# A change to a kernel

A Trainium2 kernel in Tile for eight cores. Each change is traced through the code before it is run; then its result is given, and at the end why.

## The inputs

From the reference program:

~~~python
kernel_name = 'mk_cond_resid_d1_seqx_r2_696c7f'
~~~

The reference program's inputs, by name, type and shape, before any split over the cores:

~~~text
x: bfloat16 [4, 1024, 512]
cond_256: bfloat16 [4, 128]
L0_cond_Wq: bfloat16 [512, 512]
L0_cond_Wk: bfloat16 [512, 512]
L0_cond_Wv: bfloat16 [512, 512]
L0_cond_Wo: bfloat16 [512, 512]
L0_cond_g1w: bfloat16 [512, 128]
L0_cond_g1b: bfloat16 [512]
L0_cond_b1w: bfloat16 [512, 128]
L0_cond_b1b: bfloat16 [512]
L0_cond_g2w: bfloat16 [512, 128]
L0_cond_g2b: bfloat16 [512]
L0_cond_b2w: bfloat16 [512, 128]
L0_cond_b2b: bfloat16 [512]
L0_cond_gate_w: bfloat16 [2048, 512]
L0_cond_hid_w: bfloat16 [2048, 512]
L0_cond_out_w: bfloat16 [512, 2048]
~~~

## The kernel

This version passes the check below.

~~~python
from contextlib import ExitStack
from itertools import chain
import concourse.bass as bass
from concourse import mybir
from concourse.libnrt import (
    PhysicalAddress,
    get_dma_mask_from_physical,
    logical_to_physical_core_id,
)
from concourse.masks import make_identity
from concourse.kernels.custom_comms.operand import DstId, remote_transfer
BF = mybir.dt.bfloat16
F32 = mybir.dt.float32
ALU = mybir.AluOpType
ACTF = mybir.ActivationFunctionType
ET = mybir.EngineType
P = 128
SC = 32.0 ** -0.5
EPS = 1e-6
REC_LO, REC_HI = 1e-18, 1e18
I32 = mybir.dt.int32
SLOTS = (0, 1, 4, 5, 2, 3, 6, 7)
def input_shard_spec():
    eight = ("core_a", "core_b", "hbm")
    return {
        "x": (("core_a", "core_b"), None, None),
        "cond_256": (("core_a", "core_b"), None),
        "L0_cond_Wq": ("hbm", None),
        "L0_cond_Wk": ("hbm", None),
        "L0_cond_Wv": ("hbm", None),
        "L0_cond_gate_w": (eight, None),
        "L0_cond_hid_w": (eight, None),
        "L0_cond_out_w": (None, eight),
    }
def phys(arm, rank):
    base = arm.logical - arm.logical % 8
    return logical_to_physical_core_id(base + rank, arm.node_id_4, trn_type="TRN2")
def route(arm, rank):
    dst = phys(arm, rank)
    return PhysicalAddress.from_phys(dst, node_id=arm.node_id_4), get_dma_mask_from_physical(arm.pa.phys, dst)
def kernel(tc, ins, outs):
    nc = tc.nc
    W = {k[len("L0_cond_"):]: v for k, v in ins.items() if k.startswith("L0_cond_")}
    x, cond = ins["x"], ins["cond_256"]
    orow = outs[0][:, :, :].rearrange("b (h q) d -> (b h) q d", h=2)
    with ExitStack() as stack:
        stack.enter_context(tc.manual_schedule(engines={ET.PE, ET.Activation, ET.DVE, ET.Pool}))
        cp = stack.enter_context(tc.sbuf_pool(name="const", bufs=1))
        wp = stack.enter_context(tc.sbuf_pool(name="work", bufs=2))
        fb = stack.enter_context(tc.sbuf_pool(name="fb", bufs=1))
        early_ctx = tc.sbuf_pool(name="early", bufs=1)
        ep = early_ctx.__enter__()
        pre_ctx = tc.psum_pool(name="pre", bufs=7)
        pp = pre_ctx.__enter__()
        every = cp.tile([P, 8, 3072], BF, name="every")
        PIECES = [(0, 2, 0, 512), (2, 1, 0, 512), (3, 1, 0, 256), (3, 1, 256, 512)]
        gats = {pc: cp.tile([P, 8, pc[1], pc[3] - pc[2]], BF, name=f"gat{i}") for i, pc in enumerate(PIECES)}
        ofull = [cp.tile([P, 2, 2, 256], BF, name=f"ofull{b}") for b in range(2)]
        mine = ep.tile([P, 3072], BF, name="mine")
        xs = ep.tile([P, 8, 512], BF, name="xs")
        gw = cp.tile([P, 4, 4, P], BF, name="gw")
        gb = cp.tile([P, 4, 4], BF, name="gb")
        tcol = cp.tile([P, 1], BF, name="tcol")
        wq = ep.tile([P, 2, 512], BF, name="wq")
        wk = ep.tile([P, 2, 512], BF, name="wk")
        wv = ep.tile([P, 2, 512], BF, name="wv")
        wg = ep.tile([P, 2, 512], BF, name="wg")
        wh = ep.tile([P, 2, 512], BF, name="wh")
        wd = ep.tile([P, 4, 256], BF, name="wd")
        wo = cp.tile([P, 4, 512], BF, name="wo")
        xo = cp.tile([P, 4, 512], BF, name="xo")
        ld = nc.sync.dma_start
        def xload(a):
            ld(out=xs[:, a:a + 2, :], in_=x[0, a * P:(a + 2) * P, :].rearrange("(t p) d -> p t d", p=P))
        def condload(i, n):
            ld(out=gw[:, i], in_=W[n + "w"].rearrange("(p c) t -> p c t", p=P))
            ld(out=gb[:, i], in_=W[n + "b"].rearrange("(p c) -> p c", p=P))
        def wload(t, n):
            ld(out=t[:], in_=W[n].rearrange("(a p) d -> p a d", p=P))
        xload(0)
        xload(4)
        ld(out=tcol[:], in_=cond[0, :].rearrange("(p o) -> p o", o=1))
        condload(0, "g1")
        condload(1, "b1")
        wload(wk, "Wk")
        wload(wq, "Wq")
        xload(2)
        xload(6)
        wload(wv, "Wv")
        wload(wg, "gate_w")
        wload(wh, "hid_w")
        wload(wd, "out_w")
        wload(wo, "Wo")
        condload(2, "g2")
        condload(3, "b2")
        pid = nc.sync.partition_id()
        own0 = nc.sync.snap((pid % 2) * 512)
        ld(out=xo[:], in_=x[0, bass.ds(own0, 512), :].rearrange("(t p) d -> p t d", p=P))
        ident = cp.tile([P, P], BF, name="ident")
        nhalf = cp.tile([P, 8], F32, name="nhalf")
        warm = cp.tile([P, 1], F32, name="warm")
        hot = cp.tile([P, 512], BF, name="hot")
        nc.vector.memset(hot[:], 0.0)
        vv = cp.tile([P, 8, 8, 33], BF, name="vv")
        nc.vector.memset(warm[:], 0.0)
        nc.scalar.activation(warm[:], warm[:], ACTF.Exp)
        nc.gpsimd.memset(nhalf[:], -0.5)
        make_identity(nc, ident[:])
        nc.gpsimd.memset(vv[:, :, :, 32:33], 1.0)
        ms = cp.tile([P, 8], F32, name="ms")
        rs = cp.tile([P, 8], F32, name="rs")
        xr = ep.tile([P, 8, 512], BF, name="xr")
        xnT = ep.tile([P, 4, 1024], BF, name="xnT")
        gbv = cp.tile([P, 4, 4], F32, name="gbv")
        gT = [cp.tile([P, 8, P], BF, name=f"gT{i}") for i in range(2)]
        wqT = ep.tile([P, 4, 256], BF, name="wqT")
        wkT = ep.tile([P, 4, 256], BF, name="wkT")
        wvT = ep.tile([P, 4, 256], BF, name="wvT")
        woT = cp.tile([P, 4, 512], BF, name="woT")
        qT = cp.tile([P, 2, 1024], BF, name="qT")
        kT = cp.tile([P, 2, 1024], BF, name="kT")
        def rms(ssq, rstd, n):
            v = wp.tile([P, 8], F32, name="rmsv")
            nc.vector.tensor_scalar(v[:, :n], ssq, 1.0 / 512, EPS, ALU.mult, ALU.add)
            nc.gpsimd.tensor_tensor(rstd, v[:, :n], nhalf[:, :n], ALU.pow)
        def sumsq(a):
            junk = wp.tile([P, 512], BF, name="junk")
            nc.scalar.activation(junk[:], xs[:, a], ACTF.Square, accum_out=ms[:, a:a + 1])
            junk = wp.tile([P, 512], BF, name="junkv")
            nc.vector.tensor_tensor_reduce(junk[:], xs[:, a + 1], xs[:, a + 1], 1.0, 0.0, ALU.mult, ALU.add, ms[:, a + 1:a + 2])
            rms(ms[:, a:a + 2], rs[:, a:a + 2], 2)
        def rescale(a):
            for t in (a, a + 1):
                nc.vector.tensor_scalar(xr[:, t], xs[:, t], rs[:, t:t + 1], None, ALU.mult)
        def copy(eng, dst, src):
            (nc.vector.tensor_copy if eng == "v" else nc.scalar.copy)(dst, src)
        def wtrans_group(pool, tag, dst, src, na, b0, per, eng, stride=False):
            pt = pool.tile([P, per, na * P], BF, name=tag)
            for b in range(per):
                for a in range(na):
                    s = src[:, a, b0 + b::4] if stride else src[:, a, (b0 + b) * P:(b0 + b + 1) * P]
                    nc.tensor.transpose(pt[:, b, a * P:(a + 1) * P], s, ident[:])
            copy(eng, dst[:, b0:b0 + per, :], pt[:])
        def cond_trans(pool, tag, i0, eng):
            pt = pool.tile([P, 8, P], BF, name=tag)
            for i in range(2):
                for c in range(4):
                    nc.tensor.transpose(pt[:, i * 4 + c], gw[:, i0 + i, c], ident[:])
            copy(eng, gT[i0 // 2][:], pt[:])
        def cond_mm(pool, tag, i0):
            pv = pool.tile([P, 8], F32, name=tag)
            for j in range(8):
                nc.tensor.matmul(pv[:, j:j + 1], gT[i0 // 2][:, j], tcol[:], start=j == 0, stop=True, skip_group_check=True)
            nc.vector.tensor_tensor(gbv[:, i0:i0 + 2].rearrange("p i c -> p (i c)"), pv[:],
                                    gb[:, i0:i0 + 2].rearrange("p i c -> p (i c)"), ALU.add)
        def affine(c, hb, src, eng):
            dst = xnT[:, c, hb * 512:(hb + 1) * 512]
            if eng == "a":
                nc.scalar.activation(dst, src, ACTF.Identity, bias=gbv[:, 1, c:c + 1], scale=gbv[:, 0, c:c + 1])
            else:
                nc.vector.tensor_scalar(dst, src, gbv[:, 0, c:c + 1], gbv[:, 1, c:c + 1], ALU.mult, ALU.add)
        def proj_mm(ps, w, quad, tb_, c):
            nc.tensor.matmul(ps[:], w[:, c, quad * P:(quad + 1) * P], xnT[:, c, tb_ * 512:(tb_ + 1) * 512], start=c == 0, stop=c == 3)
        def proj(dst, w, quad, tb_, key):
            ps = psm.tile([P, 512], F32, name="mm")
            for c in range(4):
                proj_mm(ps, w, quad, tb_, c)
            nc.vector.tensor_copy(dst[:, quad, tb_ * 512:(tb_ + 1) * 512], ps[:])
            done.add((key, quad, tb_))
            yield 1060
        def vproj(s):
            ps = psm.tile([P, 2, 256], F32, name="mm")
            for i in range(2):
                for c in range(4):
                    nc.tensor.matmul(ps[:, i], xnT[:, c, (s + i) * P:(s + i + 1) * P], wvT[:, c, :], start=c == 0, stop=c == 3)
            nc.vector.tensor_copy(vv[:, s:s + 2, :, 0:32], ps[:].rearrange("p s (h d) -> p s h d", h=8))
            done.update({("v", s), ("v", s + 1)})
            yield 1060
        def run(g):
            for _ in g:
                pass
        done = set()
        hpt = pp.tile([P, 512], F32, name="heat", bufs=1)
        def heat(n):
            for _ in range(n):
                nc.tensor.matmul(hpt[:], hot[:, 0:P], hot[:], start=True, stop=True)
        heat(10)
        sumsq(0)
        sumsq(4)
        rescale(0)
        rescale(4)
        pts = [pp.tile([P, 512], BF, name="pre") for c in range(4)]
        def xt(hs):
            for c in range(4):
                for s in (2 * hs, 2 * hs + 1):
                    nc.tensor.transpose(pts[c][:, s * P:(s + 1) * P], xr[:, SLOTS[s], c::4], ident[:])
        cond_trans(pp, "pre", 0, "a")
        xt(0)
        wtrans_group(pp, "pre", wkT, wk, 2, 0, 4, "a", True)
        xt(1)
        cond_mm(pp, "pre", 0)
        wtrans_group(pp, "pre", wqT, wq, 2, 0, 4, "a", True)
        for c in range(4):
            affine(c, 0, pts[c][:], "v")
        def sq_act(a):
            junk = wp.tile([P, 512], BF, name="junk")
            nc.scalar.activation(junk[:], xs[:, a], ACTF.Square, accum_out=ms[:, a:a + 1])
        def sq_dve(a):
            junk = wp.tile([P, 512], BF, name="junkv")
            nc.vector.tensor_tensor_reduce(junk[:], xs[:, a], xs[:, a], 1.0, 0.0, ALU.mult, ALU.add, ms[:, a:a + 1])
        sq_act(2)
        sq_act(6)
        sq_act(7)
        sq_dve(3)
        rms(ms[:, 2:4], rs[:, 2:4], 2)
        heat(2)
        psk = pp.tile([P, 512], F32, name="pre")
        for c in range(4):
            proj_mm(psk, wkT, 0, 0, c)
            if c < 3:
                heat(1)
        copy("v", kT[:, 0, 0:512], psk[:])
        psq = pp.tile([P, 512], F32, name="pre")
        for c in range(4):
            proj_mm(psq, wqT, 0, 0, c)
        copy("a", qT[:, 0, 0:512], psq[:])
        rms(ms[:, 6:8], rs[:, 6:8], 2)
        rescale(2)
        wtrans_group(pp, "pre", wvT, wv, 2, 0, 4, "v", True)
        rescale(6)
        heat(2)
        done.update({("k", 0, 0), ("q", 0, 0)})
        for gt in gats.values():
            nc.gpsimd.memzero(gt[:])
        pre_ctx.__exit__(None, None, None)
        pss = stack.enter_context(tc.psum_pool(name="ps_s", bufs=2, reuse_waits="tile"))
        psa = stack.enter_context(tc.psum_pool(name="ps_acc", bufs=2, reuse_waits="tile"))
        psm = stack.enter_context(tc.psum_pool(name="ps_mm", bufs=2, reuse_waits="tile"))
        cc = stack.enter_context(tc.collective(
            replica_groups=[list(range(8))],
            shared_outs=[every[:], ofull[0][:], ofull[1][:]] + [gt[:] for gt in gats.values()], sems=7))
        state = {}
        def filler_a():
            pt = [psm.tile([P, 2, 512], BF, name="mm") for _ in range(2)]
            for hc in range(2):
                for c in (2 * hc, 2 * hc + 1):
                    for s in range(4):
                        nc.tensor.transpose(pt[hc][:, c % 2, s * P:(s + 1) * P], xr[:, SLOTS[4 + s], c::4], ident[:])
                for c in (2 * hc, 2 * hc + 1):
                    affine(c, 1, pt[hc][:, c % 2], "v")
                yield 560
            yield from vproj(0)
            yield from proj(kT, wkT, 0, 1, "k")
            yield from vproj(2)
            mv = mine[:].rearrange("p (w k h) -> p w k h", w=3, k=4)
            for dst, src in ((mv[:, 0], wg), (mv[:, 1], wh)):
                wtrans_group(psm, "mm", dst, src, 2, 0, 4, "v", True)
                yield 560
            wtrans_group(psm, "mm", mine[:, 2048:3072].rearrange("p (k h) -> p k h", k=2), wd, 4, 0, 2, "v")
            yield 560
            done.add("mine")
            state["inc"] = cc.remote_dma_broadcast_einops(every[:], mine[:], remote_sem=cc.sems[0], repeat="R p f -> S p R f")
            yield from vproj(4)
            yield from proj(kT, wkT, 1, 0, "k")
            yield from proj(qT, wqT, 1, 0, "q")
            yield from vproj(6)
            yield from proj(kT, wkT, 1, 1, "k")
            for quad in range(2):
                yield from proj(qT, wqT, quad, 1, "q")
            done.add("early")
            for b0 in (0, 2):
                wtrans_group(psm, "mm", woT, wo, 4, b0, 2, "v")
                yield 560
            cond_trans(psm, "mm", 2, "v")
            yield 560
            cond_mm(psm, "mm", 2)
            yield 100
        ob = [cp.tile([P, 4, 256], BF, name=f"ob{b}") for b in range(2)]
        recs = [cp.tile([P, 4, 8], F32, name=f"recs{b}") for b in range(2)]
        cnt = cp.tile([P, 2], BF, name="cnt")
        ones = cp.tile([P, 1], BF, name="ones")
        nc.gpsimd.memset(ones[:], 1.0)
        flag = cp.tile([1, 2], I32, name="flag")
        ms2 = cp.tile([P, 4], F32, name="ms2")
        rs2 = cp.tile([P, 4], F32, name="rs2")
        class Fill:
            def __init__(self):
                self.q = []
                self.debt = 0.0
            def one(self):
                try:
                    return next(self.q[0])
                except StopIteration:
                    self.q.pop(0)
                    return 0
            def step(self, ns):
                self.debt += ns
                while self.q and self.debt > 0:
                    self.debt -= abs(self.one())
                if not self.q:
                    self.debt = 0.0
            def until(self, key):
                while key not in done:
                    self.debt -= self.one()
            def drain(self):
                while self.q:
                    self.one()
        fill = Fill()
        units = [(b, (2 * q, 2 * q + 1), m) for b in range(2) for q in range(2) for m in range(8)]
        Sx, accs = {}, {}
        def emit_qk(u):
            b, ps, m = u
            quad = ps[0] // 2
            fill.until(("q", quad, b))
            fill.until(("k", quad, m // 4))
            S = [pss.tile([P, 2, 512], F32, name="S") for _ in ps]
            for n, p in enumerate(ps):
                for i in range(2):
                    h = 2 * p + i
                    r = slice(32 * (h % 4), 32 * (h % 4) + 32)
                    nc.tensor.matmul(S[n][:, i], kT[r, quad, m * P:(m + 1) * P], qT[r, quad, b * 512:(b + 1) * 512], start=True, stop=True)
            for n, p in enumerate(ps):
                pT = wp.tile([P, 2, 512], BF, name="pT", bufs=8)
                nc.scalar.activation(pT[:], S[n][:], ACTF.Exp, scale=SC)
                Sx[b, p, m] = pT
        def emit_pv(u):
            b, ps, m = u
            fill.until(("v", m))
            for p in ps:
                if m == 0:
                    accs[b, p] = psa.tile([P, 8, 33], F32, name="acc")
                acc = accs[b, p]
                pT = Sx.pop((b, p, m))
                for i in range(2):
                    for t in range(4):
                        k = i * 4 + t
                        nc.tensor.matmul(acc[:, k], pT[:, i, t * P:(t + 1) * P], vv[:, m, 2 * p + i], start=(m == 0 and k == 0), stop=m == 7, skip_group_check=True)
                if m == 7:
                    rec = recs[b][:, p]
                    nc.vector.reciprocal(rec, acc[:, :, 32])
                    dst = ob[b][:, :, p * 64:(p + 1) * 64].rearrange("p t (i d) -> p i t d", i=2)
                    nc.vector.tensor_tensor(
                        dst, acc[:, :, 0:32].rearrange("p (i t) d -> p i t d", i=2),
                        rec.rearrange("p (i t) -> p i t", i=2).unsqueeze(3).to_broadcast([P, 2, 4, 32]), ALU.mult)
        qF = qT[:].rearrange("p a l -> p (a l)")
        kF = kT[:].rearrange("p a l -> p (a l)")
        vF = vv[:].rearrange("p m h d -> p (m h d)")
        oF = [o[:].rearrange("p t d -> p (t d)") for o in ob]
        GENG = mybir.ALL_ENGINES
        def guard_count(b):
            t = wp.tile([P, 32], F32, name="gt")
            r = recs[b][:].rearrange("p a k -> p (a k)")
            nc.vector.tensor_scalar(t[:], r, REC_LO, None, ALU.is_ge)
            nc.vector.scalar_tensor_tensor(t[:], r, REC_HI, t[:], ALU.is_le, ALU.mult, accum_out=cnt[:, b:b + 1])
        def guard_flag(b):
            ps = psm.tile([1, 1], F32, name="mm")
            nc.tensor.matmul(ps[:], cnt[:, b:b + 1], ones[:], start=True, stop=True)
            nc.vector.tensor_copy(flag[:, b:b + 1], ps[:])
        def guard(b):
            v = nc.values_load(flag[:, b:b + 1], engines=GENG, min_val=0, max_val=4096)
            with tc.If(v < 4096, preferred_fallthrough_block=False):
                with tc.For_i(0, 2) as quad:
                    with tc.For_i(0, 4) as t:
                        for j in range(4):
                            r = slice(32 * j, 32 * j + 32)
                            kz = fb.tile([P, 1024], BF, name="kz")
                            nc.vector.memset(kz[:], 0.0)
                            nc.vector.tensor_copy(kz[r, :], kF[r, bass.ds(quad * 1024, 1024)])
                            mx = fb.tile([P, 8], F32, name="fmx")
                            pT = fb.tile([P, 2, 512], BF, name="fp")
                            S = [psm.tile([P, 512], F32, name="mm") for _ in range(2)]
                            for i in range(2):
                                nc.tensor.matmul(S[i][:], qF[:, bass.ds(quad * 1024 + t * P + b * 512, P)],
                                                 kz[:, i * 512:(i + 1) * 512], start=True, stop=True)
                                nc.vector.reduce_max(mx[:, i:i + 1], S[i][:], axis=mybir.AxisListType.X)
                            nc.vector.tensor_tensor(mx[:, 2:3], mx[:, 0:1], mx[:, 1:2], ALU.max)
                            nc.vector.tensor_scalar(mx[:, 3:4], mx[:, 2:3], -SC, None, ALU.mult)
                            for i in range(2):
                                nc.scalar.activation(pT[:, i], S[i][:], ACTF.Exp, bias=mx[:, 3:4], scale=SC, accum_out=mx[:, 4 + i:5 + i])
                            nc.vector.tensor_tensor(mx[:, 6:7], mx[:, 4:5], mx[:, 5:6], ALU.add)
                            nc.vector.reciprocal(mx[:, 7:8], mx[:, 6:7])
                            pt = psm.tile([P, 8, P], BF, name="mm")
                            for m in range(8):
                                nc.tensor.transpose(pt[:, m], pT[:, m // 4, (m % 4) * P:(m % 4 + 1) * P], ident[:])
                            pn = fb.tile([P, 2, 512], BF, name="fn")
                            nc.vector.tensor_copy(pn[:].rearrange("p i q -> p (i q)"), pt[:].rearrange("p m q -> p (m q)"))
                            po = psm.tile([P, 32], F32, name="mm")
                            for m in range(8):
                                nc.tensor.matmul(po[:], pn[:, m // 4, (m % 4) * P:(m % 4 + 1) * P],
                                                 vF[:, bass.ds(quad * 132 + m * 264 + j * 33, 32)], start=m == 0, stop=m == 7)
                            nc.vector.tensor_scalar(oF[b][:, bass.ds(t * 256 + quad * P + j * 32, 32)], po[:], mx[:, 7:8], None, ALU.mult)
        def exchange(b):
            for arm in tc.SwitchCoreId([ET.Pool], n=256):
                s = arm.logical % 2
                tr = []
                for d in range(2):
                    pa, mask = route(arm, arm.logical % 8 - s + d)
                    tr.append(remote_transfer(
                        dst_ids=[DstId(rid=pa.rid, pnc=pa.pnc)], dma_engine_mask=mask & (0xFF00 if d else 0xFF),
                        remote_sem=cc.sems[1 + b].sem, src=ob[b][:, 2 * d:2 * d + 2, :], dst=ofull[b][:, s]))
                cc.remote_dma_fused(tr)
        late = {}
        def mlp(b, ghpool, ghname, wide):
            lp = late["lp"]
            x1, xx = late["x1"], late["xx"]
            yield -3500
            cc.wait_inc(cc.sems[1 + b], 16, acquire=[ofull[b][:]])
            oT = lp.tile([P, 4, 256], BF, name="oT")
            pt = psm.tile([P, 4, 256], BF, name="mm")
            for c in range(4):
                for t in range(2):
                    nc.tensor.transpose(pt[:, c, t * P:(t + 1) * P], ofull[b][:, c // 2, t, (c % 2) * P:(c % 2 + 1) * P], ident[:])
            nc.vector.tensor_copy(oT[:], pt[:])
            yield 560
            yield -900
            xr2 = lp.tile([P, 2, 512], BF, name="xr2")
            for t in range(2):
                ps = psm.tile([P, 512], F32, name="mm")
                for c in range(4):
                    nc.tensor.matmul(ps[:], oT[:, c, t * P:(t + 1) * P], woT[:, c, :], start=c == 0, stop=c == 3)
                g = 2 * b + t
                nc.vector.tensor_tensor(x1[:, g], ps[:], xo[:, g], ALU.add)
                junk = lp.tile([P, 512], BF, name="junk2")
                if wide:
                    nc.scalar.activation(junk[:], x1[:, g], ACTF.Square, accum_out=ms2[:, g:g + 1])
                else:
                    nc.vector.tensor_tensor_reduce(junk[:], x1[:, g], x1[:, g], 1.0, 0.0, ALU.mult, ALU.add, ms2[:, g:g + 1])
                yield 1060
            rms(ms2[:, 2 * b:2 * b + 2], rs2[:, 2 * b:2 * b + 2], 2)
            for t in range(2):
                g = 2 * b + t
                nc.gpsimd.tensor_tensor(xx[:, g], x1[:, g], xo[:, g], ALU.add)
            for t in range(2):
                g = 2 * b + t
                nc.vector.tensor_scalar(xr2[:, t], x1[:, g], rs2[:, g:g + 1], None, ALU.mult)
            yield -3500
            x2T = lp.tile([P, 4, 256], BF, name="x2T")
            pt = psm.tile([P, 4, 256], BF, name="mm")
            for c in range(4):
                for t in range(2):
                    nc.tensor.transpose(pt[:, c, t * P:(t + 1) * P], xr2[:, t, c::4], ident[:])
            for c in range(4):
                nc.vector.tensor_scalar(x2T[:, c], pt[:, c], gbv[:, 2, c:c + 1], gbv[:, 3, c:c + 1], ALU.mult, ALU.add)
            yield 560
            yield -900
            h = lp.tile([P, 16, 256], BF, name="h")
            if b == 0:
                cc.wait_inc(cc.sems[0], state["inc"], acquire=[every[:]])
            h0 = 0
            while h0 < 16:
                n = 2 if "attn" in done and h0 % 2 == 0 else 1
                gh = (pss if "attn" in done else psm).tile([P, 2, n, 256], F32, name="S" if "attn" in done else "mm")
                for wi in range(2):
                    for q in range(n):
                        r, o = (h0 + q) // 2, ((h0 + q) % 2) * P
                        for k in range(4):
                            f = wi * 1024 + k * 256 + o
                            nc.tensor.matmul(gh[:, wi, q], every[:, r, f:f + P], x2T[:, k], start=k == 0, stop=k == 3)
                th = lp.tile([P, n, 256], BF, name="th", bufs=3)
                nc.scalar.activation(th[:], gh[:, 0], ACTF.Tanh, scale=0.5)
                t1 = lp.tile([P, n, 256], F32, name="t1", bufs=3)
                nc.vector.scalar_tensor_tensor(t1[:], th[:], 1.0, gh[:, 0], ALU.add, ALU.mult)
                nc.vector.scalar_tensor_tensor(h[:, h0:h0 + n], t1[:], 0.5, gh[:, 1], ALU.mult, ALU.mult)
                h0 += n
                yield 1070 * n
            done.add(("h", b))
            res = lp.tile([P, 2, 512], BF, name="res")
            pieces = [(0, 0, 512), (1, 0, 256), (1, 256, 512)] if wide else [(0, 0, 512), (1, 0, 512)]
            for t, c0, c1 in pieces:
                ps = psm.tile([P, 512], F32, name="mm")
                for hc in range(16):
                    r, o = hc // 2, 2048 + (hc % 2) * 512
                    nc.tensor.matmul(ps[:, c0:c1], h[:, hc, t * P:(t + 1) * P], every[:, r, o + c0:o + c1], start=hc == 0, stop=hc == 15)
                    yield 0.52 * (c1 - c0)
                nc.vector.tensor_tensor(res[:, t, c0:c1], ps[:, c0:c1], xx[:, 2 * b + t, c0:c1], ALU.add)
                if wide:
                    sem = cc.sems[4 + t + (c0 > 0)]
                    send(2 * b + t, 1, c0, c1, res[:, t:t + 1, c0:c1], sem)
                    recv(2 * b + t, 1, c0, c1, sem)
            if not wide:
                send(0, 2, 0, 512, res[:], cc.sems[3])
        stores = []
        def store(dst, src):
            st = nc.sync.dma_start(out=dst, in_=src)
            for other in stores:
                tc.declare_no_dep(st.ins, other.ins, reason="output stores are disjoint")
            stores.append(st)
        def send(g, n, c0, c1, src, sem):
            for arm in tc.SwitchCoreId([ET.Pool], n=256):
                rank = arm.logical % 8
                if rank:
                    pa, mask = route(arm, 0)
                    cc.remote_dma(gats[g, n, c0, c1][:, rank], src, remote_sem=sem, pid=pa.pnc, routing_id=pa.rid, dma_engine_mask=mask)
            store(orow[0, g * P:(g + n) * P, c0:c1].rearrange("(t p) d -> p t d", p=P), src)
        def recv(g, n, c0, c1, sem):
            for arm in tc.SwitchCoreId([ET.Pool], n=256):
                if arm.logical % 8 == 0:
                    tot = sum(bin(get_dma_mask_from_physical(phys(arm, r), arm.pa.phys)).count("1") for r in range(1, 8))
                    cc.wait_inc(sem, tot, acquire=[gats[g, n, c0, c1][:]])
            for t in range(n):
                store(orow[1:8, (g + t) * P:(g + t + 1) * P, c0:c1].rearrange("r p d -> p r d"), gats[g, n, c0, c1][:, 1:8, t])
        def late_recv():
            recv(0, 2, 0, 512, cc.sems[3])
            yield 0
        LAG = 4
        fill.q.append(filler_a())
        nq = npv = 0
        issued = consumed = clock = 0
        for i in range(len(units) + LAG):
            if i < len(units):
                clock += len(units[i][1])
            else:
                clock += 1
            while nq < len(units) and issued + len(units[nq][1]) <= clock + 1:
                u = units[nq]
                if u == (1, (0, 1), 0):
                    fill.until("early")
                    early_ctx.__exit__(None, None, None)
                    late["lp"] = lp = stack.enter_context(tc.sbuf_pool(name="late", bufs=2, reuse_waits="tile"))
                    late["x1"] = lp.tile([P, 4, 512], F32, name="x1", bufs=1)
                    late["xx"] = lp.tile([P, 4, 512], F32, name="xx", bufs=1)
                emit_qk(u)
                nq += 1
                issued += len(u[1])
            while npv < len(units) and consumed + len(units[npv][1]) <= clock - LAG:
                u = units[npv]
                emit_pv(u)
                npv += 1
                consumed += len(u[1])
                if u == (0, (2, 3), 7):
                    guard_count(0)
                elif u == (1, (0, 1), 0):
                    guard_flag(0)
                elif u == (1, (0, 1), 1):
                    guard(0)
                    exchange(0)
                    fill.q.append(chain(mlp(0, psm, "mm", False), late_recv()))
            if i < 31:
                fill.step(1100 if i == 0 else 1350 if i < 8 else 700 if i < 17 else 1000 if i < 21 else 1600)
        while npv < len(units):
            emit_pv(units[npv])
            npv += 1
        done.add("attn")
        guard_count(1)
        fill.step(2140)
        guard_flag(1)
        fill.step(1600)
        guard(1)
        exchange(1)
        last = mlp(1, pss, "S", True)
        pauses = 0
        for ns in last:
            if ns < 0:
                fill.step(-ns)
                pauses += 1
            if pauses == 4:
                fill.drain()
        fill.drain()
~~~

## The check

Each version is built for the chip and then run in the instruction-level simulator with its race detector on. The run must end, and the outputs must be finite and agree with the reference within bounds. A version can fail by a data race, a semaphore race, a deadlock, NaN or inf, wrong values, a read of memory that it has not written, or a refusal by the build. The simulator fills memory that was never written with NaN and refuses most reads of bytes that still belong to an earlier tile. Tile gives a tile its slot at its first write; tiles of one tag take their slots in the order in which the code first writes them, while other ready work may be reordered; a deadlock over slots is found when the kernel is built.

## Change 1, to the kernel above

~~~diff
--- before.py
+++ after.py
@@ -1,5 +1,4 @@
 from contextlib import ExitStack
-from itertools import chain
 import concourse.bass as bass
 from concourse import mybir
 from concourse.libnrt import (
@@ -161,25 +160,9 @@
                 nc.vector.tensor_scalar(dst, src, gbv[:, 0, c:c + 1], gbv[:, 1, c:c + 1], ALU.mult, ALU.add)
         def proj_mm(ps, w, quad, tb_, c):
             nc.tensor.matmul(ps[:], w[:, c, quad * P:(quad + 1) * P], xnT[:, c, tb_ * 512:(tb_ + 1) * 512], start=c == 0, stop=c == 3)
-        def proj(dst, w, quad, tb_, key):
-            ps = psm.tile([P, 512], F32, name="mm")
-            for c in range(4):
-                proj_mm(ps, w, quad, tb_, c)
-            nc.vector.tensor_copy(dst[:, quad, tb_ * 512:(tb_ + 1) * 512], ps[:])
-            done.add((key, quad, tb_))
-            yield 1060
-        def vproj(s):
-            ps = psm.tile([P, 2, 256], F32, name="mm")
-            for i in range(2):
-                for c in range(4):
-                    nc.tensor.matmul(ps[:, i], xnT[:, c, (s + i) * P:(s + i + 1) * P], wvT[:, c, :], start=c == 0, stop=c == 3)
-            nc.vector.tensor_copy(vv[:, s:s + 2, :, 0:32], ps[:].rearrange("p s (h d) -> p s h d", h=8))
-            done.update({("v", s), ("v", s + 1)})
-            yield 1060
         def run(g):
             for _ in g:
                 pass
-        done = set()
         hpt = pp.tile([P, 512], F32, name="heat", bufs=1)
         def heat(n):
             for _ in range(n):
@@ -229,7 +212,6 @@
         wtrans_group(pp, "pre", wvT, wv, 2, 0, 4, "v", True)
         rescale(6)
         heat(2)
-        done.update({("k", 0, 0), ("q", 0, 0)})
         for gt in gats.values():
             nc.gpsimd.memzero(gt[:])
         pre_ctx.__exit__(None, None, None)
@@ -240,41 +222,6 @@
             replica_groups=[list(range(8))],
             shared_outs=[every[:], ofull[0][:], ofull[1][:]] + [gt[:] for gt in gats.values()], sems=7))
         state = {}
-        def filler_a():
-            pt = [psm.tile([P, 2, 512], BF, name="mm") for _ in range(2)]
-            for hc in range(2):
-                for c in (2 * hc, 2 * hc + 1):
-                    for s in range(4):
-                        nc.tensor.transpose(pt[hc][:, c % 2, s * P:(s + 1) * P], xr[:, SLOTS[4 + s], c::4], ident[:])
-                for c in (2 * hc, 2 * hc + 1):
-                    affine(c, 1, pt[hc][:, c % 2], "v")
-                yield 560
-            yield from vproj(0)
-            yield from proj(kT, wkT, 0, 1, "k")
-            yield from vproj(2)
-            mv = mine[:].rearrange("p (w k h) -> p w k h", w=3, k=4)
-            for dst, src in ((mv[:, 0], wg), (mv[:, 1], wh)):
-                wtrans_group(psm, "mm", dst, src, 2, 0, 4, "v", True)
-                yield 560
-            wtrans_group(psm, "mm", mine[:, 2048:3072].rearrange("p (k h) -> p k h", k=2), wd, 4, 0, 2, "v")
-            yield 560
-            done.add("mine")
-            state["inc"] = cc.remote_dma_broadcast_einops(every[:], mine[:], remote_sem=cc.sems[0], repeat="R p f -> S p R f")
-            yield from vproj(4)
-            yield from proj(kT, wkT, 1, 0, "k")
-            yield from proj(qT, wqT, 1, 0, "q")
-            yield from vproj(6)
-            yield from proj(kT, wkT, 1, 1, "k")
-            for quad in range(2):
-                yield from proj(qT, wqT, quad, 1, "q")
-            done.add("early")
-            for b0 in (0, 2):
-                wtrans_group(psm, "mm", woT, wo, 4, b0, 2, "v")
-                yield 560
-            cond_trans(psm, "mm", 2, "v")
-            yield 560
-            cond_mm(psm, "mm", 2)
-            yield 100
         ob = [cp.tile([P, 4, 256], BF, name=f"ob{b}") for b in range(2)]
         recs = [cp.tile([P, 4, 8], F32, name=f"recs{b}") for b in range(2)]
         cnt = cp.tile([P, 2], BF, name="cnt")
@@ -283,49 +230,115 @@
         flag = cp.tile([1, 2], I32, name="flag")
         ms2 = cp.tile([P, 4], F32, name="ms2")
         rs2 = cp.tile([P, 4], F32, name="rs2")
-        class Fill:
+        SEM = 0.2
+        now = {"pe": 0.0, "act": 0.0, "dve": 0.0, "pool": 0.0}
+        at = {}
+        banks = [0.0, 0.0]
+        nbank = [0]
+        def op(eng, dur, ready=0.0):
+            now[eng] = max(now[eng], ready) + dur
+            return now[eng] + SEM
+        def bank():
+            return banks[nbank[0] % 2]
+        def take(release):
+            banks[nbank[0] % 2] = release
+            nbank[0] += 1
+        def proj(dst, w, quad, tb_, key):
+            yield max(bank(), at["x", tb_]), 1.07
+            ps = psm.tile([P, 512], F32, name="mm")
+            for c in range(4):
+                proj_mm(ps, w, quad, tb_, c)
+            nc.vector.tensor_copy(dst[:, quad, tb_ * 512:(tb_ + 1) * 512], ps[:])
+            at[key, quad, tb_] = op("dve", 0.6, op("pe", 1.07, max(bank(), at["x", tb_])))
+            take(at[key, quad, tb_])
+        def vproj(s):
+            yield max(bank(), at["x", s // 4]), 1.07
+            ps = psm.tile([P, 2, 256], F32, name="mm")
+            for i in range(2):
+                for c in range(4):
+                    nc.tensor.matmul(ps[:, i], xnT[:, c, (s + i) * P:(s + i + 1) * P], wvT[:, c, :], start=c == 0, stop=c == 3)
+            nc.vector.tensor_copy(vv[:, s:s + 2, :, 0:32], ps[:].rearrange("p s (h d) -> p s h d", h=8))
+            at["v", s] = at["v", s + 1] = op("dve", 0.6, op("pe", 1.07, max(bank(), at["x", s // 4])))
+            take(at["v", s])
+        def wtrans(dst, src, na, b0, per, stride):
+            yield bank(), 0.56
+            wtrans_group(psm, "mm", dst, src, na, b0, per, "v", stride)
+            take(op("dve", 0.6, op("pe", 0.56, bank())))
+        def filler_a():
+            for hc in range(2):
+                yield max(bank(), at["xr"]), 0.56
+                pt = psm.tile([P, 2, 512], BF, name="mm")
+                for c in (2 * hc, 2 * hc + 1):
+                    for s in range(4):
+                        nc.tensor.transpose(pt[:, c % 2, s * P:(s + 1) * P], xr[:, SLOTS[4 + s], c::4], ident[:])
+                e = op("pe", 0.56, max(bank(), at["xr"]))
+                for c in (2 * hc, 2 * hc + 1):
+                    affine(c, 1, pt[:, c % 2], "v")
+                    at["x", 1] = op("dve", 0.45, e)
+                take(at["x", 1])
+            yield from vproj(0)
+            yield from proj(kT, wkT, 0, 1, "k")
+            yield from vproj(2)
+            mv = mine[:].rearrange("p (w k h) -> p w k h", w=3, k=4)
+            yield from wtrans(mv[:, 0], wg, 2, 0, 4, True)
+            yield from wtrans(mv[:, 1], wh, 2, 0, 4, True)
+            yield from wtrans(mine[:, 2048:3072].rearrange("p (k h) -> p k h", k=2), wd, 4, 0, 2, False)
+            state["inc"] = cc.remote_dma_broadcast_einops(every[:], mine[:], remote_sem=cc.sems[0], repeat="R p f -> S p R f")
+            at["every"] = now["dve"] + 22.0
+            yield from vproj(4)
+            yield from proj(kT, wkT, 1, 0, "k")
+            yield from proj(qT, wqT, 1, 0, "q")
+            yield from vproj(6)
+            yield from proj(kT, wkT, 1, 1, "k")
+            for quad in range(2):
+                yield from proj(qT, wqT, quad, 1, "q")
+            at["early"] = 0.0
+            for b0 in (0, 2):
+                yield from wtrans(woT, wo, 4, b0, 2, False)
+            yield bank(), 0.56
+            cond_trans(psm, "mm", 2, "v")
+            e = op("dve", 0.6, op("pe", 0.56, bank()))
+            take(e)
+            yield max(bank(), e), 0.1
+            cond_mm(psm, "mm", 2)
+            take(op("dve", 0.1, op("pe", 0.1, max(bank(), e))))
+        class Source:
             def __init__(self):
                 self.q = []
-                self.debt = 0.0
-            def one(self):
-                try:
-                    return next(self.q[0])
-                except StopIteration:
+                self.head = None
+            def add(self, g):
+                self.q.append(g)
+            def peek(self):
+                while self.head is None and self.q:
+                    self.head = next(self.q[0], None)
+                    if self.head is None:
+                        self.q.pop(0)
+                return self.head
+            def emit(self):
+                self.peek()
+                self.head = next(self.q[0], None)
+                if self.head is None:
                     self.q.pop(0)
-                    return 0
-            def step(self, ns):
-                self.debt += ns
-                while self.q and self.debt > 0:
-                    self.debt -= abs(self.one())
-                if not self.q:
-                    self.debt = 0.0
-            def until(self, key):
-                while key not in done:
-                    self.debt -= self.one()
-            def drain(self):
-                while self.q:
-                    self.one()
-        fill = Fill()
+        fill, chain_b, urgent = Source(), Source(), Source()
         units = [(b, (2 * q, 2 * q + 1), m) for b in range(2) for q in range(2) for m in range(8)]
         Sx, accs = {}, {}
         def emit_qk(u):
             b, ps, m = u
             quad = ps[0] // 2
-            fill.until(("q", quad, b))
-            fill.until(("k", quad, m // 4))
             S = [pss.tile([P, 2, 512], F32, name="S") for _ in ps]
             for n, p in enumerate(ps):
                 for i in range(2):
                     h = 2 * p + i
                     r = slice(32 * (h % 4), 32 * (h % 4) + 32)
                     nc.tensor.matmul(S[n][:, i], kT[r, quad, m * P:(m + 1) * P], qT[r, quad, b * 512:(b + 1) * 512], start=True, stop=True)
+            e = op("pe", 0.49, max(at["q", quad, b], at["k", quad, m // 4], at.get("S", 0.0)))
             for n, p in enumerate(ps):
                 pT = wp.tile([P, 2, 512], BF, name="pT", bufs=8)
                 nc.scalar.activation(pT[:], S[n][:], ACTF.Exp, scale=SC)
                 Sx[b, p, m] = pT
+                at["S"] = at["exp", u] = op("act", 0.904, e)
         def emit_pv(u):
             b, ps, m = u
-            fill.until(("v", m))
             for p in ps:
                 if m == 0:
                     accs[b, p] = psa.tile([P, 8, 33], F32, name="acc")
@@ -335,6 +348,7 @@
                     for t in range(4):
                         k = i * 4 + t
                         nc.tensor.matmul(acc[:, k], pT[:, i, t * P:(t + 1) * P], vv[:, m, 2 * p + i], start=(m == 0 and k == 0), stop=m == 7, skip_group_check=True)
+                e = op("pe", 0.23, max(at["exp", u], at["v", m], at.get("acc", 0.0) if m == 0 else 0.0))
                 if m == 7:
                     rec = recs[b][:, p]
                     nc.vector.reciprocal(rec, acc[:, :, 32])
@@ -342,6 +356,9 @@
                     nc.vector.tensor_tensor(
                         dst, acc[:, :, 0:32].rearrange("p (i t) d -> p i t d", i=2),
                         rec.rearrange("p (i t) -> p i t", i=2).unsqueeze(3).to_broadcast([P, 2, 4, 32]), ALU.mult)
+                    at["accn"] = op("dve", 0.6, e)
+            if m == 7:
+                at["acc"] = at["accn"]
         qF = qT[:].rearrange("p a l -> p (a l)")
         kF = kT[:].rearrange("p a l -> p (a l)")
         vF = vv[:].rearrange("p m h d -> p (m h d)")
@@ -400,84 +417,116 @@
                         remote_sem=cc.sems[1 + b].sem, src=ob[b][:, 2 * d:2 * d + 2, :], dst=ofull[b][:, s]))
                 cc.remote_dma_fused(tr)
         late = {}
-        def mlp(b, ghpool, ghname, wide):
+        def guarded(b):
+            guard_count(b)
+            e = op("dve", 0.2)
+            yield max(bank(), e), 0.1
+            guard_flag(b)
+            e = op("dve", 0.1, op("pe", 0.1, max(bank(), e)))
+            take(e)
+            yield e, 1.5
+            guard(b)
+            for eng in ("pe", "act", "dve"):
+                op(eng, 1.2, e)
+            exchange(b)
+            at["o", b] = now["pe"] + 3.0
+            (chain_b if b else fill).add(mlp(b))
+        def mlp(b):
             lp = late["lp"]
             x1, xx = late["x1"], late["xx"]
-            yield -3500
             cc.wait_inc(cc.sems[1 + b], 16, acquire=[ofull[b][:]])
+            yield max(bank(), at["o", b]), 0.56
             oT = lp.tile([P, 4, 256], BF, name="oT")
             pt = psm.tile([P, 4, 256], BF, name="mm")
             for c in range(4):
                 for t in range(2):
                     nc.tensor.transpose(pt[:, c, t * P:(t + 1) * P], ofull[b][:, c // 2, t, (c % 2) * P:(c % 2 + 1) * P], ident[:])
             nc.vector.tensor_copy(oT[:], pt[:])
-            yield 560
-            yield -900
+            e = op("dve", 0.6, op("pe", 0.56, max(bank(), at["o", b])))
+            take(e)
             xr2 = lp.tile([P, 2, 512], BF, name="xr2")
             for t in range(2):
+                yield max(bank(), e), 1.07
                 ps = psm.tile([P, 512], F32, name="mm")
                 for c in range(4):
                     nc.tensor.matmul(ps[:], oT[:, c, t * P:(t + 1) * P], woT[:, c, :], start=c == 0, stop=c == 3)
                 g = 2 * b + t
                 nc.vector.tensor_tensor(x1[:, g], ps[:], xo[:, g], ALU.add)
+                d = op("dve", 0.6, op("pe", 1.07, max(bank(), e)))
+                take(d)
                 junk = lp.tile([P, 512], BF, name="junk2")
-                if wide:
+                if b:
                     nc.scalar.activation(junk[:], x1[:, g], ACTF.Square, accum_out=ms2[:, g:g + 1])
+                    d = op("act", 0.62, d)
                 else:
                     nc.vector.tensor_tensor_reduce(junk[:], x1[:, g], x1[:, g], 1.0, 0.0, ALU.mult, ALU.add, ms2[:, g:g + 1])
-                yield 1060
+                    d = op("dve", 0.6, d)
             rms(ms2[:, 2 * b:2 * b + 2], rs2[:, 2 * b:2 * b + 2], 2)
+            d = op("pool", 0.67, op("dve", 0.1, d))
+            for t in range(2):
+                g = 2 * b + t
+                nc.vector.tensor_scalar(xr2[:, t], x1[:, g], rs2[:, g:g + 1], None, ALU.mult)
+                e = op("dve", 0.4, d)
             for t in range(2):
                 g = 2 * b + t
                 nc.gpsimd.tensor_tensor(xx[:, g], x1[:, g], xo[:, g], ALU.add)
-            for t in range(2):
-                g = 2 * b + t
-                nc.vector.tensor_scalar(xr2[:, t], x1[:, g], rs2[:, g:g + 1], None, ALU.mult)
-            yield -3500
+            yield max(bank(), e), 0.56
             x2T = lp.tile([P, 4, 256], BF, name="x2T")
             pt = psm.tile([P, 4, 256], BF, name="mm")
             for c in range(4):
                 for t in range(2):
                     nc.tensor.transpose(pt[:, c, t * P:(t + 1) * P], xr2[:, t, c::4], ident[:])
+            e = op("pe", 0.56, max(bank(), e))
             for c in range(4):
                 nc.vector.tensor_scalar(x2T[:, c], pt[:, c], gbv[:, 2, c:c + 1], gbv[:, 3, c:c + 1], ALU.mult, ALU.add)
-            yield 560
-            yield -900
+                d = op("dve", 0.32, e)
+            take(d)
+            at["x2", b] = d
             h = lp.tile([P, 16, 256], BF, name="h")
             if b == 0:
                 cc.wait_inc(cc.sems[0], state["inc"], acquire=[every[:]])
             h0 = 0
             while h0 < 16:
-                n = 2 if "attn" in done and h0 % 2 == 0 else 1
-                gh = (pss if "attn" in done else psm).tile([P, 2, n, 256], F32, name="S" if "attn" in done else "mm")
+                wide = "attn" in at and h0 % 2 == 0
+                n = 2 if wide else 1
+                ready = max(d, at["every"], (0.0 if "attn" in at else bank()))
+                yield ready, 1.07 * n
+                wide = "attn" in at
+                n = 2 if wide and h0 % 2 == 0 else 1
+                gh = (pss if wide else psm).tile([P, 2, n, 256], F32, name="S" if wide else "mm")
                 for wi in range(2):
                     for q in range(n):
                         r, o = (h0 + q) // 2, ((h0 + q) % 2) * P
                         for k in range(4):
                             f = wi * 1024 + k * 256 + o
                             nc.tensor.matmul(gh[:, wi, q], every[:, r, f:f + P], x2T[:, k], start=k == 0, stop=k == 3)
+                e = op("pe", 1.07 * n, ready)
                 th = lp.tile([P, n, 256], BF, name="th", bufs=3)
                 nc.scalar.activation(th[:], gh[:, 0], ACTF.Tanh, scale=0.5)
                 t1 = lp.tile([P, n, 256], F32, name="t1", bufs=3)
                 nc.vector.scalar_tensor_tensor(t1[:], th[:], 1.0, gh[:, 0], ALU.add, ALU.mult)
                 nc.vector.scalar_tensor_tensor(h[:, h0:h0 + n], t1[:], 0.5, gh[:, 1], ALU.mult, ALU.mult)
+                e = op("dve", 0.47 * n + 0.2, op("act", 0.27 * n, e))
+                if not wide:
+                    take(e)
                 h0 += n
-                yield 1070 * n
-            done.add(("h", b))
+            hr = e
             res = lp.tile([P, 2, 512], BF, name="res")
-            pieces = [(0, 0, 512), (1, 0, 256), (1, 256, 512)] if wide else [(0, 0, 512), (1, 0, 512)]
+            pieces = [(0, 0, 512), (1, 0, 256), (1, 256, 512)] if b else [(0, 0, 512), (1, 0, 512)]
             for t, c0, c1 in pieces:
+                yield max(hr, bank()), 0.0083 * (c1 - c0)
                 ps = psm.tile([P, 512], F32, name="mm")
                 for hc in range(16):
                     r, o = hc // 2, 2048 + (hc % 2) * 512
                     nc.tensor.matmul(ps[:, c0:c1], h[:, hc, t * P:(t + 1) * P], every[:, r, o + c0:o + c1], start=hc == 0, stop=hc == 15)
-                    yield 0.52 * (c1 - c0)
+                e = op("pe", 0.0083 * (c1 - c0), max(hr, bank()))
                 nc.vector.tensor_tensor(res[:, t, c0:c1], ps[:, c0:c1], xx[:, 2 * b + t, c0:c1], ALU.add)
-                if wide:
+                take(op("dve", 0.6, e))
+                if b:
                     sem = cc.sems[4 + t + (c0 > 0)]
                     send(2 * b + t, 1, c0, c1, res[:, t:t + 1, c0:c1], sem)
                     recv(2 * b + t, 1, c0, c1, sem)
-            if not wide:
+            if not b:
                 send(0, 2, 0, 512, res[:], cc.sems[3])
         stores = []
         def store(dst, src):
@@ -499,60 +548,68 @@
                     cc.wait_inc(sem, tot, acquire=[gats[g, n, c0, c1][:]])
             for t in range(n):
                 store(orow[1:8, (g + t) * P:(g + t + 1) * P, c0:c1].rearrange("r p d -> p r d"), gats[g, n, c0, c1][:, 1:8, t])
-        def late_recv():
-            recv(0, 2, 0, 512, cc.sems[3])
-            yield 0
-        LAG = 4
-        fill.q.append(filler_a())
+        for quad, hb in ((0, 0),):
+            at["k", quad, hb] = at["q", quad, hb] = 0.0
+        at["x", 0] = 0.0
+        at["xr"] = 0.7
+        fill.add(filler_a())
         nq = npv = 0
-        issued = consumed = clock = 0
-        for i in range(len(units) + LAG):
-            if i < len(units):
-                clock += len(units[i][1])
-            else:
-                clock += 1
-            while nq < len(units) and issued + len(units[nq][1]) <= clock + 1:
+        EPSL, SLACK = 0.05, 0.35
+        while npv < len(units):
+            cand = []
+            if urgent.peek():
+                cand.append((urgent.peek()[0], 0, urgent.emit))
+            starved = False
+            if nq < len(units):
+                b, ps, m = units[nq]
+                kq, kk = ("q", ps[0] // 2, b), ("k", ps[0] // 2, m // 4)
+                if kq not in at or kk not in at:
+                    starved = True
+                elif nq - npv < 4:
+                    cand.append((max(at[kq], at[kk], at.get("S", 0.0)), 1, "qk"))
+            if npv < nq:
+                u = units[npv]
+                if ("v", u[2]) not in at:
+                    starved = True
+                else:
+                    cand.append((max(at["exp", u], at["v", u[2]], at.get("acc", 0.0) if u[2] == 0 else 0.0), 2, "pv"))
+            qk_ready = [c[0] for c in cand if c[1] == 1]
+            if fill.peek():
+                r, dur = fill.peek()
+                free = starved or not qk_ready or ("mlp0" in at) or max(now["pe"], r) + dur <= qk_ready[0] + SLACK
+                if free:
+                    cand.append((r, 0.5 if starved else 3, fill.emit))
+            ready = [c for c in cand if c[0] <= now["pe"] + EPSL]
+            pick = min(ready, key=lambda c: c[1]) if ready else min(cand, key=lambda c: c[0])
+            if pick[2] == "qk":
                 u = units[nq]
                 if u == (1, (0, 1), 0):
-                    fill.until("early")
+                    while "early" not in at:
+                        fill.emit()
                     early_ctx.__exit__(None, None, None)
                     late["lp"] = lp = stack.enter_context(tc.sbuf_pool(name="late", bufs=2, reuse_waits="tile"))
                     late["x1"] = lp.tile([P, 4, 512], F32, name="x1", bufs=1)
                     late["xx"] = lp.tile([P, 4, 512], F32, name="xx", bufs=1)
                 emit_qk(u)
                 nq += 1
-                issued += len(u[1])
-            while npv < len(units) and consumed + len(units[npv][1]) <= clock - LAG:
+            elif pick[2] == "pv":
                 u = units[npv]
                 emit_pv(u)
                 npv += 1
-                consumed += len(u[1])
-                if u == (0, (2, 3), 7):
-                    guard_count(0)
-                elif u == (1, (0, 1), 0):
-                    guard_flag(0)
-                elif u == (1, (0, 1), 1):
-                    guard(0)
-                    exchange(0)
-                    fill.q.append(chain(mlp(0, psm, "mm", False), late_recv()))
-            if i < 31:
-                fill.step(1100 if i == 0 else 1350 if i < 8 else 700 if i < 17 else 1000 if i < 21 else 1600)
-        while npv < len(units):
-            emit_pv(units[npv])
-            npv += 1
-        done.add("attn")
-        guard_count(1)
-        fill.step(2140)
-        guard_flag(1)
-        fill.step(1600)
-        guard(1)
-        exchange(1)
-        last = mlp(1, pss, "S", True)
-        pauses = 0
-        for ns in last:
-            if ns < 0:
-                fill.step(-ns)
-                pauses += 1
-            if pauses == 4:
-                fill.drain()
-        fill.drain()
+                if u[1:] == ((2, 3), 7):
+                    urgent.add(guarded(u[0]))
+                    if u[0] == 0:
+                        at["mlp0"] = 0.0
+            else:
+                pick[2]()
+        at["attn"] = 0.0
+        late_recv = False
+        while urgent.peek() or chain_b.peek() or fill.peek():
+            order = [urgent, chain_b, fill] if ("x2", 1) not in at else [fill, chain_b]
+            cand = [(x.peek()[0], i, x) for i, x in enumerate(order) if x.peek() and not (urgent.peek() and x.peek()[1] > 2.2)]
+            ready = [c for c in cand if c[0] <= now["pe"] + EPSL]
+            pick = min(ready, key=lambda c: c[1]) if ready else min(cand, key=lambda c: c[0])
+            pick[2].emit()
+            if not late_recv and not fill.peek() and ("x2", 1) in at:
+                recv(0, 2, 0, 512, cc.sems[3])
+                late_recv = True
~~~

### Trace

1. Hunks in order.
 - The `chain` import, the old `proj`/`vproj`, the `done` set and the old `filler_a` go.
 - A time model (`now`, `at`, `banks`, `op`, `bank`, `take`) arrives. It is Python only and emits no instruction.
 - `proj`, `vproj`, `wtrans` and `filler_a` return as generators that yield before their work. They use psm tag "mm"; `filler_a` takes one `pt` at a time instead of two.
 - `Fill` becomes `Source`, with three queues.
 - `emit_qk`/`emit_pv` lose `fill.until` and record times (pss "S", psa "acc", wp "pT").
 - `guarded(b)` wraps guard and exchange (`cnt`, `flag`, sems 1 and 2).
 - `mlp` is re-cut: `xx` moves after `xr2`, and the 16-matmul output pieces no longer yield inside.
 - The main loop chooses by readiness. A tail loop places `recv(0, ...)` on sem 3.

2. Are any removed names still read? `done` was read in `mlp` and in `Fill.until`, which `emit_qk`, `emit_pv` and the main loop called; all are rewritten. `chain(` is gone; `chain_b` is a new object. `late_recv` is now a flag. The call `wtrans_group(psm, "mm", dst, src, na, b0, per, "v", stride)` matches the signature. The initial keys `at["k",0,0]`, `at["q",0,0]`, `at["x",0]` and `at["xr"]` are set before any generator starts. Nothing dangles.

3. Does a QK or PV read kT, qT or vv before its write is issued? `kq not in at or kk not in at` sets `starved` and leaves the QK out of `cand`. `("v", u[2]) not in at` does the same for the PV.
 - First trip: QK 0 goes. PV 0 lacks v0, so fill ranks 0.5 and emits both transposes, then `vproj(0)`, which sets v0 and v1.
 - Middle: unit 4 needs `("k",0,1)`; unit 8 needs `("k",1,0)` and `("q",1,0)`. Each key is set in the same emission as its `tensor_copy`.
 - `at["x",1]` exists before `proj(...,0,1)` is advanced, since both `hc` trips precede it. Each write is therefore traced before its read, and Tile orders them.

4. Could the slots deadlock? pT has 8 buffers. `nq - npv < 4` admits at most four units of two tiles, exactly 8, and a fifth unit's exps come after the PV that frees two. QK n+1 needs both S slots, which exp n frees; exp n waits at most for PV n-4, earlier on the PE. Both accs are released by the DVE work emitted with `m == 7`.

5. psm has two slots. Could two generators hold "mm" tiles open across a yield? In every new generator the yield comes before `psm.tile`, and the last reader is emitted before the next yield: for instance the `tensor_copy`, the affine pair, the `x1` add, the `x2T` `tensor_scalar`s, the two `scalar_tensor_tensor` on `gh`, or the `res` add. So the interleaving of fill, `chain_b` and `urgent` cannot hold a third slot. Banks: pss 2×2, psa 2×1, psm 2×1, eight in all.

6. Does `gh` with n=2 break accumulation? One `wi` row is 2×256 fp32, 2 KiB, one bank. The q=1 start matmul clears that bank's bits, but q=0 has finished its k=3 matmul; the Trainium skill's PSUM page says such a start clears bits, not data. The mode is re-read after the yield, so an odd `h0` gets n=1, and the count reaches 16 exactly.

7. Early pool: are `mine`, `xr`, `xnT`, `wd` and the rest of `ep` finished with in the trace before the exit? QK of unit 16 forces `while "early" not in at: fill.emit()`, and "early" is set after the last `proj`. What follows in the filler uses `wo`, `gw` and `gb`, all in `cp`.

8. `mlp(0)` reads `late["lp"]` at its first peek. Can that precede unit 16's QK? `guarded(0)` starts after PV 15. QK 16 and PV 15 become ready at the same value, since `at["S"]` and `at["exp", u]` are one assignment, and QK ranks first. If `("q",0,1)` is late, `filler_a` still has its q11 projection, two woT transposes and two condition steps to give, and QK 16 outranks those fills once ready. `mlp(0)` queues behind them. The order holds on the modelled times.

9. Guard: `recs[b]` is complete when PV `((2,3),7)` has been emitted, and `guard_count` runs at the next peek. Then come flag, guard and exchange, so `ob[b]` is final before the remote DMA. `at["o", b]` is set before `mlp(b)` is added.

10. Does `mlp(1)` use woT, gbv or `every` before they are there? Only `b == 0` waits on sem 0. From unit 16 on, "mlp0" makes fill always free, over 16 units of about 2.7 µs in the model. Only five filler items and four `mlp(0)` steps are needed to reach that wait. The tail also puts fill first once `("x2",1)` exists. So the acquire precedes `mlp(1)`'s reads.

11. Cross-core waits: all eight cores share one trace order. `exchange(b)` precedes its `wait_inc(..., 16)`; the broadcast precedes the sem 0 wait; `send` precedes each `recv`. For sem 3, `not fill.peek()` means `mlp(0)` has ended and sent. Is the receive ever skipped? The test follows every emit, and the final emit leaves fill empty with `("x2",1)` set, so it runs once. No cycle results.

12. Could a tail `cand` be empty? With urgent pending, its own durations of 0.1 and 1.5 pass the 2.2 filter; with none pending the filter is off. Late tiles `h`, `res`, `oT` and `x2T` have two slots for two mlps, and th and t1 live within one emission. Moving `xx` after `xr2` keeps its write ahead of the `res` add that reads it.

13. Weighing: no fault was found. The riskiest new accesses are `mlp(1)`'s reads of `every` without a wait of its own, closed by `mlp(0)`'s `cc.wait_inc(cc.sems[0], ...)` traced earlier, and `late["lp"]`, closed by QK rank 1 against fill rank 3. Both rest on modelled times. The forecast is a pass.

Verdict before the run: it passes the check (chance of passing: 77 in 100).

### Result

The version passed the check.

## Why change 1 passed

A near version deadlocked:

~~~text
concourse.bass_interp.DeadlockException: Deadlock detected!
Tile mm_2191 (needed by I-2161, BassTileConditionalBlock from kernel.py::378) is waiting for a slot of tag 'mm' (without tag= or offset=, a tile's tag is its name) of pool 'ps_mm' (bufs=2); only 1 of that tag's slots is held (by mm_2131), but this control-flow block can't start until as many are free as its body uses.
If the tiles on a line above must be live at the same time, raise bufs= for their tag or give some of them another tag.
Core 0, ins I-2338, BassTileSwitchBlock from kernel.py::410 deadlocked waiting for instruction I-2337, InstTensorScalarPtr from kernel.py::408 to complete in instruction I-2338
[cut]
~~~

From that version to this one:

~~~diff
--- before.py
+++ after.py
@@ -515,13 +515,10 @@
             pieces = [(0, 0, 512), (1, 0, 256), (1, 256, 512)] if b else [(0, 0, 512), (1, 0, 512)]
             for t, c0, c1 in pieces:
-                ps = None
-                for hq in range(0, 16, 4):
-                    yield max(hr, bank()), 0.0021 * (c1 - c0)
-                    if ps is None:
-                        ps = psm.tile([P, 512], F32, name="mm")
-                    for hc in range(hq, hq + 4):
-                        r, o = hc // 2, 2048 + (hc % 2) * 512
-                        nc.tensor.matmul(ps[:, c0:c1], h[:, hc, t * P:(t + 1) * P], every[:, r, o + c0:o + c1], start=hc == 0, stop=hc == 15)
-                    e = op("pe", 0.0021 * (c1 - c0), max(hr, bank()))
+                yield max(hr, bank()), 0.0083 * (c1 - c0)
+                ps = psm.tile([P, 512], F32, name="mm")
+                for hc in range(16):
+                    r, o = hc // 2, 2048 + (hc % 2) * 512
+                    nc.tensor.matmul(ps[:, c0:c1], h[:, hc, t * P:(t + 1) * P], every[:, r, o + c0:o + c1], start=hc == 0, stop=hc == 15)
+                e = op("pe", 0.0083 * (c1 - c0), max(hr, bank()))
                 nc.vector.tensor_tensor(res[:, t, c0:c1], ps[:, c0:c1], xx[:, 2 * b + t, c0:c1], ALU.add)
                 take(op("dve", 0.6, e))
@@ -610,5 +607,5 @@
         while urgent.peek() or chain_b.peek() or fill.peek():
             order = [urgent, chain_b, fill] if ("x2", 1) not in at else [fill, chain_b]
-            cand = [(x.peek()[0], i, x) for i, x in enumerate(order) if x.peek()]
+            cand = [(x.peek()[0], i, x) for i, x in enumerate(order) if x.peek() and not (urgent.peek() and x.peek()[1] > 2.2)]
             ready = [c for c in cand if c[0] <= now["pe"] + EPSL]
             pick = min(ready, key=lambda c: c[1]) if ready else min(cand, key=lambda c: c[0])
~~~

The weak place is psm, `bufs=2`, shared by every generator and by the body of `tc.If(v < 4096, ...)` in `guard(b)`, which writes "mm" tiles: two live `S` tiles, then `pt` and `po`. The message states the deciding rule: a control-flow block cannot start until as many slots of the tag are free as its body uses. So no "mm" tile may be open in the trace when `guard` is emitted.

In the near version the output piece yielded four times per tile. `ps` was made in the first quarter and freed only by the `res` add after the last. Between quarters the picker could emit `urgent`, whose `guarded(1)` puts the block there. The block waits for `mm_2131`, which by elimination is that `ps`, since no other "mm" tile of the near version is open across a yield; the remaining matmuls and the `res` add that would free it come later in the trace, and `tc.manual_schedule`, which lists PE and DVE, keeps them behind the block, so the block and the tile wait on each other. The message does not name the tile's line.

In this version the single `yield` stands before `ps = psm.tile(...)`, and all 16 matmuls and the add follow without a yield. Every other generator also closes its "mm" tile before yielding, so both slots become free before the block. The second hunk, which drops pieces longer than 2.2 while `urgent` is pending, only shifts order: at 512 columns a piece is 4.25.

On a chip. No chip run of this version is shown, and a pass in the simulator leaves that open.

The trace in hindsight. Step 5 decided it: the yield precedes `psm.tile` and the last reader precedes the next yield. It spoke of a third slot; the stricter need, both slots free for the guard's block, follows from the same fact but was not stated.

Step 4 holds: QK is a candidate only while `nq - npv < 4`, so the exps of a fifth unit are emitted after a PV that has read, and so frees, two `pT` tiles.

Steps 8 and 10 rested on modelled times, a guess; the pass settles that `late["lp"]` existed at trace time and that no read of `every` was found unordered.

To carry over. When work is cut into generators that interleave, check every yield at which a control-flow block that makes new tiles of a tag can be emitted: the tiles of that tag left open there must leave free, at the block's start, as many slots as its body needs for those new tiles.
